# A change to a kernel

A Trainium2 kernel in raw Bass. Each change is traced through the code before it is run; then its result is given, and at the end why.

## The inputs

From the reference program:

~~~python
kernel_name = 'mk_xattn_seq_d4_seqx_r4_6c2546'
~~~

The reference program's inputs, by name, type and shape:

~~~text
x: float32 [16, 128, 256]
ctx_1024: float32 [16, 128, 256]
mask_BxS2_ik1: int32 [16, 128]
mask_1x1xSxS2_fk1: float32 [1, 1, 128, 128]
mask_Bx1x1xS2_fk0: float32 [16, 1, 1, 128]
mask_SxS_bk1: bool [128, 128]
L0_xattn_Wq: float32 [256, 256]
L0_xattn_Wk: float32 [256, 256]
L0_xattn_Wv: float32 [256, 256]
L0_xattn_Wo: float32 [256, 256]
L0_xattn_W1: float32 [256, 1024]
L0_xattn_b1: float32 [1024]
L0_xattn_W2: float32 [1024, 256]
L0_xattn_b2: float32 [256]
L0_xattn_ln1_g: float32 [256]
L0_xattn_ln1_b: float32 [256]
L0_xattn_ln2_g: float32 [256]
L0_xattn_ln2_b: float32 [256]
L1_xattn_ln1_g: float32 [256]
L1_xattn_ln1_b: float32 [256]
L1_xattn_ln2_g: float32 [256]
L1_xattn_ln2_b: float32 [256]
L1_xattn_ln3_g: float32 [256]
L1_xattn_ln3_b: float32 [256]
L1_xattn_a1_wq: float32 [256, 256]
L1_xattn_a1_wk: float32 [256, 256]
L1_xattn_a1_wv: float32 [256, 256]
L1_xattn_a1_wo: float32 [256, 256]
L1_xattn_a1_bo: float32 [256]
L1_xattn_a2_wq: float32 [256, 256]
L1_xattn_a2_wk: float32 [256, 256]
L1_xattn_a2_wv: float32 [256, 256]
L1_xattn_a2_wo: float32 [256, 256]
L1_xattn_a2_bo: float32 [256]
L1_xattn_ff_w1: float32 [256, 2048]
L1_xattn_ff_b1: float32 [2048]
L1_xattn_ff_w2: float32 [1024, 256]
L1_xattn_ff_b2: float32 [256]
L1_xattn_d_q1: float32 [1]
L1_xattn_d_k1: float32 [1]
L1_xattn_d_v1: float32 [1]
L1_xattn_d_w1: float32 [1]
L1_xattn_d_q2: float32 [1]
L1_xattn_d_k2: float32 [1]
L1_xattn_d_v2: float32 [1]
L1_xattn_d_w2: float32 [1]
L2_xattn_mha1_wq: float32 [256, 256]
L2_xattn_mha1_bq: float32 [256]
L2_xattn_mha1_wk: float32 [256, 256]
L2_xattn_mha1_bk: float32 [256]
L2_xattn_mha1_wv: float32 [256, 256]
L2_xattn_mha1_bv: float32 [256]
L2_xattn_mha1_wo: float32 [256, 256]
L2_xattn_mha1_bo: float32 [256]
L2_xattn_mha2_wq: float32 [256, 256]
L2_xattn_mha2_bq: float32 [256]
L2_xattn_mha2_wk: float32 [256, 256]
L2_xattn_mha2_bk: float32 [256]
L2_xattn_mha2_wv: float32 [256, 256]
L2_xattn_mha2_bv: float32 [256]
L2_xattn_mha2_wo: float32 [256, 256]
L2_xattn_mha2_bo: float32 [256]
L2_xattn_ffn_w1: float32 [256, 1024]
L2_xattn_ffn_b1: float32 [1024]
L2_xattn_ffn_w2: float32 [1024, 256]
L2_xattn_ffn_b2: float32 [256]
L2_xattn_ln1_g: float32 [256]
L2_xattn_ln1_b: float32 [256]
L2_xattn_ln2_g: float32 [256]
L2_xattn_ln2_b: float32 [256]
L2_xattn_ln3_g: float32 [256]
L2_xattn_ln3_b: float32 [256]
L3_xattn_ca_qw: float32 [256, 256]
L3_xattn_ca_qb: float32 [256]
L3_xattn_ca_kw: float32 [256, 256]
L3_xattn_ca_kb: float32 [256]
L3_xattn_ca_vw: float32 [256, 256]
L3_xattn_ca_vb: float32 [256]
L3_xattn_ca_ow: float32 [256, 256]
L3_xattn_ca_ob: float32 [256]
L3_xattn_sa_qw: float32 [256, 256]
L3_xattn_sa_qb: float32 [256]
L3_xattn_sa_kw: float32 [256, 256]
L3_xattn_sa_kb: float32 [256]
L3_xattn_sa_vw: float32 [256, 256]
L3_xattn_sa_vb: float32 [256]
L3_xattn_sa_ow: float32 [256, 256]
L3_xattn_sa_ob: float32 [256]
L3_xattn_w1: float32 [256, 1024]
L3_xattn_b1: float32 [1024]
L3_xattn_w2: float32 [1024, 256]
L3_xattn_b2: float32 [256]
L3_xattn_ln1_g: float32 [256]
L3_xattn_ln1_b: float32 [256]
L3_xattn_ln2_g: float32 [256]
L3_xattn_ln2_b: float32 [256]
L3_xattn_ln3_g: float32 [256]
L3_xattn_ln3_b: float32 [256]
~~~

## The kernel

This version passes the check below. Parts that the changes do not touch are left out, as marked.

~~~python
import concourse.bass as bass
from concourse import mybir
from contextlib import ExitStack
FP32 = mybir.dt.float32
BF16 = mybir.dt.bfloat16
ALU = mybir.AluOpType
ACT = mybir.ActivationFunctionType
AX = mybir.AxisListType
B, S, D, H, FF = 16, 128, 256, 16, 1024
DH = D // H
P = 128
C = D // P
G = 2
ST = 2
NG = B // (G * ST)
T = G * S
FC = FF // P
HC = H // C
HU = 4
US = HU * S
UJ = H // HU
U = G * UJ
MAGIC = 12582912.0
STEPS = [
    [("ctx", {}), ("stage", {}), ("tin", {}), ("local", {}), ("out", {"w": "Wo"}),
     ("norm", {"eps": 1e-5}), ("post", {"g": "L0_ln1_g", "b": "L0_ln1_b"}), ("tin", {"g": "L0_ln1_g", "b": "L0_ln1_b"}),
     ("bias", {"v": "L0_b2"}), ("ffn", {"w1": "W1", "b1": "L0_b1", "w2": "W2", "act": "relu"}),
     ("norm", {"eps": 1e-5}), ("post", {"g": "L0_ln2_g", "b": "L0_ln2_b"})],
    [("ctx", {}),
     ("norm", {"eps": 1e-5}), ("tin", {"g": "L1_ln1_g", "b": "L1_ln1_b"}), ("bias", {"v": "L1_a1_bo"}),
     ("att", {"w": "a1_w%s", "src": "self", "quant": 0}), ("out", {"w": "a1_wo"}),
     ("norm", {"eps": 1e-5}), ("tin", {"g": "L1_ln2_g", "b": "L1_ln2_b"}), ("bias", {"v": "L1_a2_bo"}),
     ("att", {"w": "a2_w%s", "src": "ctx", "quant": 1}), ("out", {"w": "a2_wo"}),
     ("norm", {"eps": 1e-5}), ("tin", {"g": "L1_ln3_g", "b": "L1_ln3_b"}), ("bias", {"v": "L1_ff_b2"}),
     ("ffn", {"w1": "ff_w1", "b1": "L1_ff_b1", "w2": "ff_w2", "act": "geglu"})],
    [("ctx", {}), ("stage", {}), ("tin", {}), ("bias", {"v": "L2_mha1_bo"}),
     ("att", {"w": "mha1_w%s", "src": "self", "b": "L2_mha1_b%s", "mask": "look"}), ("out", {"w": "mha1_wo"}),
     ("norm", {"eps": 1e-6}), ("post", {"g": "L2_ln1_g", "b": "L2_ln1_b"}), ("tin", {"g": "L2_ln1_g", "b": "L2_ln1_b"}),
     ("bias", {"v": "L2_mha2_bo"}),
     ("att", {"w": "mha2_w%s", "src": "ctx", "b": "L2_mha2_b%s", "mask": "pad"}), ("out", {"w": "mha2_wo"}),
     ("norm", {"eps": 1e-6}), ("post", {"g": "L2_ln2_g", "b": "L2_ln2_b"}), ("tin", {"g": "L2_ln2_g", "b": "L2_ln2_b"}),
     ("bias", {"v": "L2_ffn_b2"}), ("ffn", {"w1": "ffn_w1", "b1": "L2_ffn_b1", "w2": "ffn_w2", "act": "relu"}),
     ("norm", {"eps": 1e-6}), ("post", {"g": "L2_ln3_g", "b": "L2_ln3_b"})],
    [("ctx", {}),
     ("norm", {"eps": 1e-5}), ("tin", {"g": "L3_ln1_g", "b": "L3_ln1_b"}), ("bias", {"v": "L3_ca_ob"}),
     ("att", {"w": "ca_%sw", "src": "ctx", "b": "L3_ca_%sb"}), ("out", {"w": "ca_ow"}),
     ("norm", {"eps": 1e-5}), ("tin", {"g": "L3_ln2_g", "b": "L3_ln2_b"}), ("bias", {"v": "L3_sa_ob"}),
     ("att", {"w": "sa_%sw", "src": "self", "b": "L3_sa_%sb", "mask": "drop"}), ("out", {"w": "sa_ow"}),
     ("norm", {"eps": 1e-5}), ("tin", {"g": "L3_ln3_g", "b": "L3_ln3_b"}), ("bias", {"v": "L3_b2"}),
     ("ffn", {"w1": "w1", "b1": "L3_b1", "w2": "w2", "act": "gelu"})],
]
NL = len(STEPS)
def pieces_of(kind, arg):
    if kind == "att":
        return [("k", 1), ("q", 1), ("v", 1)]
    if kind == "local":
        return [("qk", 1), ("lv", 1)]
    if kind == "out":
        return [("ot", 2), ("y", 0), ("sum", 1)]
    if kind == "ffn":
        n = FC if arg["act"] == "geglu" else FC // 2
        return [(f"f{f}", 1 + (f == n - 1)) for f in range(n)] + [("y2", 0), ("sum", 1)]
    if kind == "norm":
        return [("norm", 1), ("scale", 2)]
    return [(kind, {"ctx": 0, "tin": 2, "stage": 2, "post": 0, "bias": 0}[kind])]
def events_of(kind, arg):
    ev = [kind]
    if kind in ("out", "ffn"):
        ev.append("yadd")
    if kind == "att" and "quant" in arg:
        ev.append("qatt")
    if kind == "ffn" and arg["act"] == "geglu":
        ev.append("geglu")
    if kind == "ffn":
        ev += ["hid"] * (FC if arg["act"] == "geglu" else FC // 2)
    if kind in ("att", "local"):
        ev.append("mix")
    return ev
KINDS = ["ctx", "stage", "norm", "tin", "bias", "local", "att", "qatt", "mix", "out", "ffn", "geglu", "hid", "yadd", "post"]
PER_PASS = {k: [sum(events_of(*s).count(k) for s in layer) for layer in STEPS] for k in KINDS}
PER_PASS["mix_phase"] = [ST * n for n in PER_PASS["mix"]]
PER_PASS["att_phase"] = [ST * n for n in PER_PASS["att"]]
PER_PASS["qatt_phase"] = [ST * n for n in PER_PASS["qatt"]]
PER_PASS["local_phase"] = [ST * n for n in PER_PASS["local"]]
PER_PASS["masked_phase"] = [ST * sum("mask" in arg for _, arg in layer) for layer in STEPS]
FROM_ONE = ("post", "yadd", "tin", "ffn",  "mix_phase", "att_phase", "local_phase")
BEFORE = {k: [(k in FROM_ONE) + NG * sum(PER_PASS[k][:n]) for n in range(NL + 1)] for k in PER_PASS}
def layer_plan(layer):
    n = {k: 0 for k in KINDS}
    plan, chain, spot = [], [], 0
    for kind, arg in STEPS[layer]:
        for piece, spots in pieces_of(kind, arg):
            chain.append((piece, spot, arg, dict(n)))
            spot += spots
        if kind in ("att", "local"):
            plan += [chain, (kind, arg, dict(n))]
            chain, spot = [], 0
        for e in events_of(kind, arg):
            n[e] += 1
    return plan + [chain]
PLAN = [layer_plan(layer) for layer in range(NL)]
def join(layer, after, end, start):
    last, first = PLAN[layer][-1], PLAN[after][0]
    spot_of = {piece: spot for piece, spot, _, _ in last}
    y2 = spot_of["y2"]
    kinds = [piece for piece, _, _, _ in first]
    if "stage" in kinds:
        at = {"ctx": spot_of["y"] + 2, "stage": y2 - 4}
    elif STEPS[layer][-1][0] == "ffn":
        at = {"ctx": spot_of["y"] + 2, "norm": y2 - 4, "scale": y2 - 3}
    else:
        y2 = last[-1][1] + 3
        at = {"ctx": spot_of["y"] + 2, "norm": y2 - 3, "scale": y2 - 2}
    tin = [spot for piece, spot, _, _ in first if piece == "tin"][0]
    pieces = [(at.get(piece, y2 + spot - tin), start, piece, arg, n) for piece, spot, arg, n in first]
    pieces += [(spot, end, piece, arg, n) for piece, spot, arg, n in last]
    return pieces
def together(mix, steps, pieces, late):
    spots = max(max(p[0] for p in pieces) + 1, steps - late) + late
    for i in range(spots):
        if i < steps:
            mix(i)
        for spot, emit, piece, arg, n in pieces:
            if spot == i - late:
                emit(piece, arg, n)
def layer_weights():
    def dd(names, pre):
        return [(n, pre + n, D, D) for n in names]
    return [
        dd(["Wq", "Wk", "Wv", "Wo"], "L0_xattn_") + [("W1", "L0_xattn_W1", D, FF), ("W2", "L0_xattn_W2", FF, D)],
        dd(["a1_wq", "a1_wk", "a1_wv", "a1_wo", "a2_wq", "a2_wk", "a2_wv", "a2_wo"], "L1_xattn_")
        + [("ff_w1", "L1_xattn_ff_w1", D, 2 * FF), ("ff_w2", "L1_xattn_ff_w2", FF, D)],
        dd(["mha1_wq", "mha1_wk", "mha1_wv", "mha1_wo", "mha2_wq", "mha2_wk", "mha2_wv", "mha2_wo"], "L2_xattn_")
        + [("ffn_w1", "L2_xattn_ffn_w1", D, FF), ("ffn_w2", "L2_xattn_ffn_w2", FF, D)],
        dd(["ca_qw", "ca_kw", "ca_vw", "ca_ow", "sa_qw", "sa_kw", "sa_vw", "sa_ow"], "L3_xattn_")
        + [("w1", "L3_xattn_w1", D, FF), ("w2", "L3_xattn_w2", FF, D)],
    ]
WEIGHTS = layer_weights()
COLUMNS = [("L0_ln1_g", D), ("L0_ln1_b", D), ("L0_b1", FF)] \
    + [(f"L1_ln{n}_{v}", D) for n in (1, 2, 3) for v in "gb"] + [("L1_ff_b1", 2 * FF)] \
    + [(f"L2_mha{n}_b{v}", D) for n in (1, 2) for v in "qk"] + [(f"L2_ln{n}_{v}", D) for n in (1, 2) for v in "gb"] \
    + [("L2_ffn_b1", FF)] \
    + [(f"L3_{n}_{v}b", D) for n in ("ca", "sa") for v in "qk"] + [(f"L3_ln{n}_{v}", D) for n in (1, 2, 3) for v in "gb"] \
    + [("L3_b1", FF)]
ROWS = ["L0_ln1_g", "L0_ln1_b", "L0_b2", "L0_ln2_g", "L0_ln2_b", "L1_a1_bo", "L1_a2_bo", "L1_ff_b2",
        "L2_mha1_bo", "L2_mha1_bv", "L2_ln1_g", "L2_ln1_b", "L2_mha2_bo", "L2_mha2_bv", "L2_ln2_g", "L2_ln2_b",
        "L2_ffn_b2", "L2_ln3_g", "L2_ln3_b", "L3_ca_ob", "L3_ca_vb", "L3_sa_ob", "L3_sa_vb", "L3_b2"]
DELTAS = ["d_q1", "d_k1", "d_v1", "d_w1", "d_q2", "d_k2", "d_v2", "d_w2"]
def program(nc, a, out):
    ctx = ExitStack()
    with ctx:
        def sb(name, shape, dt=FP32):
            return ctx.enter_context(nc.sbuf_tensor(name, shape, dt))
        def two(name, shape, dt=FP32):
            return [sb(f"{name}{st}", shape, dt) for st in range(ST)]
        def sem(name):
            return ctx.enter_context(nc.semaphore(name))
        w_slot = [sb("w_slot0", [P, C * 4 * 2 * D + 2 * C * FF]), sb("w_slot1", [P, C * 8 * D + C * 2 * FF + FC * D])]
        x_all = sb("x_all", [P, B, D])
        xn = two("xn", [P, G, D])
        ctx_in = two("ctx_in", [P, G, D])
        hT = two("hT", [P, C, T])
        cT = two("cT", [P, C, T])
        QT = two("QT", [P, C, T])
        KT = two("KT", [P, C, T])
        V = two("V", [P, G, H, DH + 1])
        O = two("O", [P, G, D])
        OT = two("OT", [P, C, T])
        QKb = two("QKb", [P, 2, C, T], BF16)
        QTb = [b[:, 0] for b in QKb]
        KTb = [b[:, 1] for b in QKb]
        xc = [b[:, :, :, :].rearrange("p a c t -> p (a c t)").bitcast(FP32).rearrange("p (g d) -> p g d", g=G) for b in QKb]
        Vb = two("Vb", [P, G, D], BF16)
        hid = sb("hid", [P, FC, T])
        gate = sb("gate", [P, 2, T])
        NP = 8
        NK = 4
        work = sb("work", [P, (NP + NK + 2) * US + US])
        ident = sb("ident", [P, P])
        ident_b = sb("ident_b", [P, P], BF16)
        own_head = sb("own_head", [P, HC])
        own_head_b = sb("own_head_b", [P, HC], BF16)
        vrows = sb("vrows", [P, P])
        vcols = sb("vcols", [P, P])
        vcols_q = sb("vcols_q", [P, P])
        rows = sb("rows", [P, len(ROWS), D])
        look = sb("look", [P, S])
        pad = sb("pad", [P, B, S])
        drop_in = sb("drop_in", [P, S], mybir.dt.uint8)
        drop = sb("drop", [P, S])
        live = sb("live", [P, 3])
        keep_in = sb("keep_in", [P, B], mybir.dt.int32)
        keep = sb("keep", [P, B])
        deltas = sb("deltas", [P, 8])
        rdeltas = sb("rdeltas", [P, 8])
        score_scale = sb("score_scale", [P, 2])
        out_scale = sb("out_scale", [P, 2])
        neg_half = sb("neg_half", [P, G])
# ... lines 199 to 206 left out
        oinv = sb("oinv", [P, G, H])
        prob = [work[:, US * n:US * (n + 1)] for n in range(NP)]
        KB = [work[:, US * (NP + n):US * (NP + 1 + n)] for n in range(NK)]
        PT = [work[:, US * (NP + NK + n):US * (NP + NK + 1 + n)] for n in range(2)]
        probb = [work[:, US * (NP + NK + 2) + US // 2 * n:US * (NP + NK + 2) + US // 2 * (n + 1)].bitcast(BF16) for n in range(2)]
        KBb = [k[:, 0:US // 2].bitcast(BF16) for k in KB]
        PTb = [p[:, 0:US // 2].bitcast(BF16) for p in PT]
        HALF = D * H // 2
        prodA, prodB, prodD = [work[:, HALF * n:HALF * (n + 1)] for n in range(3)]
        E = work[:, 3 * HALF:3 * HALF + G * D].rearrange("p (g d) -> p g d", g=G)
        V0 = [work[:, 3 * HALF + (1 + st) * G * D:3 * HALF + (2 + st) * G * D].rearrange("p (g d h) -> p g d h", g=G, h=H) for st in range(ST)]
        ps = ctx.enter_context(nc.psum_tensor("ps", [P, 8, 512], FP32))
        def bank(n, width=512):
            return ps[:, n, 0:width]
        one, other = bank(6), bank(7)
        once = """vrows_loaded rows_loaded small_loaded x_first x_rest stored waits_passed live_step
            ident_zeroed ident_ready own_set own_half own_ready consts_ready vcols_ps tables_ready
            KB_ready scores_ps masked max_ready shifted exp_ready sum_ready inv_ready winv_ready weighted rounded prob_ready
            PT_ps PT_ready o_ps oinv_ready o_ready
            A_low A_high E_low_ps E_high_ps E_max E_shift E_exp E_sum E_inv E_ready B_low B_high B_high_ps""".split()
        s = {n: sem(n) for n in once}
# ... lines 228 to 233 left out
        def use(kind, layer, g, k):
            n = PER_PASS[kind][layer]
            return g * n + (BEFORE[kind][layer] + k)
        def phase(kind, layer, g, mix, st):
            return use(kind + "_phase", layer, g, ST * mix + st)
        weight = []
        for layer in range(NL):
# ... lines 241 to 251 left out
        def col(name, c, table=vcols):
            return table[:, col_at[name][0] + c:col_at[name][0] + c + 1]
        def row(name):
            return rows[:, ROWS.index(name), :]
        def src_of(name):
            return a[name[0:3] + "xattn_" + name[3:]]
        def seq(g, st, j=0):
            return g * (ST * G) + (st * G + j)
        def x_of(g, st, j):
            return x_all[:, bass.ds(seq(g, st, j), 1), :]
        def tok(j):
            return slice(j * S, (j + 1) * S)
        def wait_apart(eng, signal, value):
            eng.wait_ge(signal, value)
            eng.sem_inc(s["waits_passed"], 1)
        def passes(eng, emit_mix, emit_piece, late, before_last=lambda layer: None):
            def chain(layer, g, st, number):
                return [(spot, emit_piece(layer, g, st), piece, arg, n) for piece, spot, arg, n in PLAN[layer][2 * number]]
            def joined(layer, g, after, st):
                return join(layer, after[0], emit_piece(layer, g, st), emit_piece(*after, st))
            def attend(layer, g, st, mix, pieces):
                kind, arg, n = PLAN[layer][2 * mix + 1]
                together(emit_mix(kind, layer, g, st, arg, n, mix), STEPS_OF[kind], pieces, late)
            def one_pass(layer, g, after):
                n_mix = len(PLAN[layer]) // 2
                for m in range(n_mix):
                    if m:
                        attend(layer, g, 0, m, chain(layer, g, 1, m))
                    attend(layer, g, 1, m, joined(layer, g, after, 0) if m == n_mix - 1 and after else chain(layer, g, 0, m + 1))
                if after:
                    attend(*after, 0, 0, joined(layer, g, after, 1))
                else:
                    together(None, 0, chain(layer, g, 1, n_mix), late)
            together(None, 0, chain(0, 0, 0, 0), late)
            attend(0, 0, 0, 0, chain(0, 0, 1, 0))
            for layer in range(NL):
                with eng.Fori(0, NG - 1) as g:
                    one_pass(layer, g, (layer, g + 1))
                before_last(layer)
                one_pass(layer, NG - 1, (layer + 1, 0) if layer + 1 < NL else None)
        N_SMALL = 4 + len(DELTAS)
        block = ctx.enter_context(nc.Block())
        @block.sync
        def _(sp):
# ... lines 296 to 299 left out
            def load_weights(layer):
                for name, arg, k, n in WEIGHTS[layer]:
                    done = w_att[layer] if n == D and k == D else w_ffn[layer]
                    sp.dma_start(weight[layer][name], a[arg].rearrange("(c p) n -> p c n", p=P)).then_inc(done, 16)
            def load_ctx(t, g):
                for st in range(ST):
                    sp.wait_ge(c[st]["ctx_ps"], t)
                    sp.dma_start(ctx_in[st][:, :, :], ctx_view[:, bass.ds(seq(g, st), G), :]).then_inc(c[st]["ctx_loaded"], 16)
# ... lines 308 to 340 left out
        ATT_LAG = {False: 2, True: 4}
        LATE = 1
        LOCAL_STEPS = {
# ... lines 344 to 348 left out
        STEPS_OF = {"att": U + ATT_LAG[True] + 1, "local": 7}
        PARTS = 2
        HP = H // PARTS
        def energy_parts(st, j, half, part):
            hs, x = slice(part * HP, (part + 1) * HP), DH // 2
            prod = (prodD if half else prodA)[:, part * HP * P:(part + 1) * HP * P].rearrange("p (h x y) -> p h x y", h=HP, x=x)
            qq = QT[st][:, j, :].rearrange("p (h d) -> p h d", h=H)[:, hs, half * x:(half + 1) * x].unsqueeze(3).broadcast_to([P, HP, x, DH])
            kk = KT[st][:, j, :].rearrange("p (h d) -> p h d", h=H)[:, hs, :].unsqueeze(2).broadcast_to([P, HP, x, DH])
            return prod, qq, kk
        def output_parts(st, j, half):
            x = DH // 2
            prod = (prodD if half else prodB).rearrange("p (y x h) -> p y x h", y=DH, x=x)
            e = E[:, j, half * P:(half + 1) * P].rearrange("p (x y) -> p y x", y=DH).unsqueeze(3).broadcast_to([P, DH, x, H])
            v = V0[st][:, j, :, :].unsqueeze(2).broadcast_to([P, DH, x, H])
            return prod, e, v
        @block.tensor
        def _(pe):
            def product(dst, lhsT, rhs, chunks):
                for k in range(chunks):
                    mm = pe.matmul(dst, lhsT(k), rhs(k), start=(k == 0), stop=(k == chunks - 1))
                return mm
            def emit_piece(layer, g, st):
                q = c[st]
                w = weight[layer]
                def turned(dst, src):
                    for m in range(C):
                        for j in range(G):
                            mm = pe.transpose(dst[:, m * T + j * S:m * T + (j + 1) * S], src[:, j, m * P:(m + 1) * P], ident[:, :])
                    return mm
                def emit(piece, arg, n):
                    if piece == "ctx":
                        pe.wait_ge(q["ctx_loaded"], 16 * (use("ctx", layer, g, 0) + 1))
# ... lines 381 to 417 left out
                    elif piece == "lv":
                        for j in range(G):
                            mm = product(other[:, j * D:(j + 1) * D], lambda k: cT[st][:, k, tok(j)], lambda k: w["Wv"][:, k, :], C)
                        mm.then_inc(q["lv_ps"], 1)
                    elif piece == "ot" and layer > 0:
                        if st == 1 and layer == NL - 1 and isinstance(g, int) and n["out"] == PER_PASS["out"][layer] - 1:
                            pe.wait_ge(c[0]["yadd_done"], G * BEFORE["yadd"][NL])
                        pe.wait_ge(s["o_ready"], G * (phase("mix", layer, g, n["mix"] - 1, st) + 1))
                        turned(one, O[st]).then_inc(q["ot_ps"], 1)
                    elif piece == "y":
# ... lines 428 to 431 left out
                    elif piece[0] == "f":
# ... lines 433 to 435 left out
                        if f == 0:
                            pe.wait_ge(q["hT_ready"], C * use("tin", layer, g, n["tin"]))
                            if layer < NL - 1 or not isinstance(g, int):
                                pe.wait_ge(q["ctx_ready"], use("ctx", layer, g, 0) + 2)
                        if arg["act"] == "geglu":
# ... lines 441 to 452 left out
                    elif piece == "y2":
# ... lines 454 to 456 left out
                        mm.then_inc(q["y_ps"], 1)
                return emit
            def emit_mix(kind, layer, g, st, arg, n, mix):
                q = c[st]
                if kind == "local":
                    lp = phase("local", layer, g, mix, st)
                    OT_ps = bank((4, 2)[st])
                    def energies(j):
                        for half, prod, ready, done in ((1, prodD, "A_high", "E_high_ps"), (0, prodA, "A_low", "E_low_ps")):
                            for h in range(H):
                                if h % HP == 0:
                                    pe.wait_ge(s[ready], PARTS * (G * (lp - 1) + j) + h // HP + 1)
                                mm = pe.matmul(bank(j)[:, half * P:(half + 1) * P], ident[:, :], prod[:, h * P:(h + 1) * P],
                                               start=(h == 0), stop=(h == H - 1))
                            mm.then_inc(s[done], 1)
                    def outputs(j):
                        for half, prod, ready, done in ((1, prodD, "B_high", "B_high_ps"), (0, prodB, "B_low", "o_ready")):
                            pe.wait_ge(s[ready], G * (lp - 1) + j + 1)
                            for d in range(DH):
                                mm = pe.matmul(OT_ps[:, half * T + j * S:half * T + (j + 1) * S], prod[:, d * P:(d + 1) * P], ident[:, :],
                                               start=(d == 0), stop=(d == DH - 1))
                            mm.then_inc(s[done], 1)
                    def step(i):
                        if i == 0:
                            pe.wait_ge(q["locV_ready"], use("local", layer, g, 0) + 1)
                            pe.wait_ge(q["yadd_done"], G * use("yadd", layer, g, 0))
                            pe.wait_ge(q["locQ_ready"], G * (use("local", layer, g, 0) + 1))
                        for f, j in LOCAL_STEPS["pe"].get(i, ()):
                            (energies if f == "E" else outputs)(j)
                    return step
                quant = "quant" in arg
                ap = phase("att", layer, g, mix, st)
                mp = phase("mix", layer, g, mix, st)
                q_at, k_at = (QTb[st], KBb) if quant else (QT[st], KB)
                eye, width = (ident_b, DH) if quant else (ident, DH + 1)
                lag = ATT_LAG[quant]
                def scores(u):
                    j, m = u // UJ, u % UJ // 2
                    if u == 0:
                        att = use("att", layer, g, n["att"])
                        pe.wait_ge(q["q_ready"], C * (att + 1))
                        pe.wait_ge(q["k_ready"], C * (att + 1))
                    if u == 1:
                        pe.wait_ge(q["v_ready"], G * (use("att", layer, g, n["att"]) + 1))
                    pe.wait_ge(s["KB_ready"], U * ap + u + 1)
                    pe.wait_ge(s["shifted"], U * ap + u - 1)
                    pe.matmul(bank(u % 2), q_at[:, m, tok(j)], k_at[u % NK], start=True, stop=True).then_inc(s["scores_ps"], 1)
                def turn(u):
                    if quant:
                        pe.wait_ge(s["prob_ready"], U * phase("qatt", layer, g, mix, st) + u + 1)
                    else:
                        pe.wait_ge(s["exp_ready"], U * ap + u + 1)
                    pe.wait_ge(s["PT_ready"], U * ap + u - 1)
                    for h in range(HU):
                        if quant:
                            mm = pe.transpose(bank(2 + u % 2).bitcast(BF16)[:, tok(h)], probb[u % 2][:, tok(h)], eye[:, :])
                        else:
                            mm = pe.transpose(bank(2 + u % 2)[:, tok(h)], prob[u % NP][:, tok(h)], eye[:, :])
                    mm.then_inc(s["PT_ps"], 1)
                def values(u):
                    j = u // UJ
                    pe.wait_ge(s["PT_ready"], U * ap + u + 1)
                    if u % UJ == 0:
                        pe.wait_ge(s["o_ready"], G * (mp - 1) + j + 1)
                    for h in range(HU):
                        hh = u % UJ * HU + h
                        rhs = Vb[st][:, j, hh * DH:(hh + 1) * DH] if quant else V[st][:, j, hh, :]
                        mm = pe.matmul(bank(4 + j)[:, hh * width:(hh + 1) * width], (PTb if quant else PT)[u % 2][:, tok(h)], rhs,
                                       start=True, stop=True)
                    mm.then_inc(s["o_ps"], 1)
                def step(i):
                    if i < U:
                        scores(i)
                    if 0 <= i - lag < U:
                        turn(i - lag)
                    if 0 <= i - lag - 1 < U:
                        values(i - lag - 1)
                return step
            def weights_there(layer):
                n_att = sum(1 for w in WEIGHTS[layer] if w[2] == D and w[3] == D)
                pe.wait_ge(w_att[layer], 16 * n_att)
                pe.wait_ge(w_ffn[layer], 16 * (len(WEIGHTS[layer]) - n_att))
# ... lines 539 to 546 left out
        def _(act):
            def emit_piece(layer, g, st):
                q = c[st]
                def emit(piece, arg, n):
                    if piece == "ctx":
                        act.wait_ge(q["ctx_ps"], use("ctx", layer, g, 0) + 1)
                        act.activation(cT[st].rearrange("p c t -> p (c t)"), one, ACT.Copy).then_inc(q["ctx_ready"], 1)
                    elif piece == "stage":
                        if layer == 0:
                            act.wait_ge(s["x_first"], 16)
                            if not isinstance(g, int) or g > 0:
                                act.wait_ge(s["x_rest"], 16)
                        else:
                            act.wait_ge(q["yadd_done"], G * use("yadd", layer - 1, g + 1, 0))
                        act.wait_ge(q["tin_ps"], use("tin", layer, g, 0))
                        act.activation(xc[st], x_all[:, bass.ds(seq(g, st), G), :], ACT.Copy).then_inc(q["xc_ready"], 1)
                    elif piece == "tin":
                        act.wait_ge(q["tin_ps"], use("tin", layer, g, n["tin"]) + 1)
                        for m in range(C):
                            if arg:
                                act.activation(hT[st][:, m, :], other[:, m * T:(m + 1) * T], ACT.Identity, bias=col(arg["b"], m),
                                               scale=col(arg["g"], m)).then_inc(q["hT_ready"], 1)
                            else:
                                act.activation(hT[st][:, m, :], other[:, m * T:(m + 1) * T], ACT.Copy).then_inc(q["hT_ready"], 1)
                    elif piece == "q" and "quant" not in arg:
                        act.wait_ge(q["q_ps"], use("att", layer, g, n["att"]) + 1)
                        for m in range(C):
                            act.activation(QT[st][:, m, :], one[:, m * T:(m + 1) * T], ACT.Identity, scale=float(DH) ** -0.5,
                                           bias=col(arg["b"] % "q", m, vcols_q)).then_inc(q["q_ready"], 1)
                    elif piece == "k" and "quant" not in arg:
                        act.wait_ge(q["k_ps"], use("att", layer, g, n["att"]) + 1)
                        for m in range(C):
                            act.activation(KT[st][:, m, :], other[:, m * T:(m + 1) * T], ACT.Identity,
                                           bias=col(arg["b"] % "k", m)).then_inc(q["k_ready"], 1)
                    elif piece == "qk":
                        for j in range(G):
                            b = bank((4, 2)[st] + j)
                            act.wait_ge(q["qk_ps"], G * use("local", layer, g, 0) + j + 1)
                            act.activation(KT[st][:, j, :], b[:, D:2 * D], ACT.Copy, scale=keep[:, bass.ds(seq(g, st, j), 1)])\
                                .then_inc(q["locK_ready"], 1)
                            act.activation(QT[st][:, j, :], b[:, 0:D], ACT.Copy).then_inc(q["locQ_ready"], 1)
                    elif piece == "lv":
                        act.wait_ge(q["lv_ps"], use("local", layer, g, 0) + 1)
                        act.activation(V0[st], other.rearrange("p (g h d) -> p g d h", g=G, h=H), ACT.Copy).then_inc(q["locV_ready"], 1)
                    elif piece == "ot":
                        if layer == 0:
                            act.wait_ge(s["o_ready"], G * (phase("mix", layer, g, n["mix"] - 1, st) + 1))
                            src = bank((4, 2)[st])
                        else:
                            act.wait_ge(q["ot_ps"], use("out", layer, g, n["out"]) + 1 - BEFORE["out"][1])
                            src = one
                        act.activation(OT[st].rearrange("p c t -> p (c t)"), src, ACT.Copy).then_inc(q["ot_ready"], 1)
                    elif piece[0] == "f":
                        f = int(piece[1:])
                        k = use("ffn", layer, g, n["ffn"])
                        b = one if f % 2 == 0 else other
                        if arg["act"] == "geglu":
                            kg = use("geglu", layer, g, 0)
                            act.wait_ge(q["hid_ps"], use("hid", layer, g, 0) + f + 1)
                            if f >= 2:
                                act.wait_ge(q["hid_ready"], FC * k + f - 1)
                            act.activation(gate[:, f % 2, :], b[:, 0:T], ACT.Gelu, bias=col(arg["b1"], FC + f)).then_inc(q["gate_ready"], 1)
                        else:
                            act.wait_ge(q["hid_ps"], use("hid", layer, g, 0) + f + 1)
                            for e in range(2):
                                m = 2 * f + e
                                act.activation(hid[:, m, :], b[:, e * T:(e + 1) * T], ACT.Relu if arg["act"] == "relu" else ACT.Gelu,
                                               bias=col(arg["b1"], m)).then_inc(q["hid_ready"], 1)
                return emit
            def emit_mix(kind, layer, g, st, arg, n, mix):
                if kind == "local":
                    lp = phase("local", layer, g, mix, st)
                    def step(i):
                        for j in LOCAL_STEPS["act"].get(i, ()):
                            act.wait_ge(s["E_shift"], G * (lp - 1) + j + 1)
                            act.activation(E[:, j, :], E[:, j, :], ACT.Exp).then_inc(s["E_exp"], 1)
                    return step
                quant = "quant" in arg
                ap = phase("att", layer, g, mix, st)
                lag = ATT_LAG[quant]
                def step(i):
                    if i < U:
                        act.wait_ge(s["shifted"], U * ap + i + 1)
                        scale = score_scale[:, arg["quant"]:arg["quant"] + 1] if quant else 1.0
                        act.activation(prob[i % NP], prob[i % NP], ACT.Exp, scale=scale).then_inc(s["exp_ready"], 1)
                    u = i - lag + 1
                    if quant and 0 <= u < U:
                        act.wait_ge(s["rounded"], U * phase("qatt", layer, g, mix, st) + u + 1)
                        act.wait_ge(s["PT_ps"], U * ap + u - 1)
                        act.activation(probb[u % 2], prob[u % NP], ACT.Copy, bias=-MAGIC).then_inc(s["prob_ready"], 1)
                    u = i - lag
                    if 0 <= u < U:
                        act.wait_ge(s["o_ps"], U * ap + u - 1)
                        act.wait_ge(s["PT_ps"], U * ap + u + 1)
                        if quant:
                            act.activation(PTb[u % 2], bank(2 + u % 2).bitcast(BF16)[:, 0:US], ACT.Copy).then_inc(s["PT_ready"], 1)
                        else:
                            act.activation(PT[u % 2], bank(2 + u % 2), ACT.Copy).then_inc(s["PT_ready"], 1)
                return step
            act.wait_ge(s["tables_ready"], 1)
            passes(act, emit_mix, emit_piece, LATE)
        @block.vector
        def _(dve):
            def emit_piece(layer, g, st):
                q = c[st]
                def quantise(dst, scratch, src, delta, at, done, count):
                    dve.tensor_scalar(scratch, src, rdeltas[:, delta:delta + 1], -128.0, ALU.mult, ALU.max).then_inc(q["quant_a"], 1)
                    dve.wait_ge(q["quant_a"], at + 1)
                    dve.tensor_scalar(scratch, scratch, 127.0, MAGIC, ALU.min, ALU.add).then_inc(q["quant_b"], 1)
                    dve.wait_ge(q["quant_b"], at + 1)
                    dve.tensor_scalar(dst, scratch, MAGIC, None, ALU.subtract).then_inc(done, count)
                def emit(piece, arg, n):
                    if piece == "norm":
                        k = use("norm", layer, g, n["norm"])
                        if n["yadd"]:
                            dve.wait_ge(q["yadd_done"], G * use("yadd", layer, g, n["yadd"]))
                        else:
                            dve.wait_ge(q["yadd_done"], G * use("yadd", layer - 1, g + 1, 0))
                        if n["post"]:
                            wait_apart(dve, q["post_done"], G * use("post", layer, g, n["post"]))
                        else:
                            wait_apart(dve, q["post_done"], G * use("post", max(layer - 1, 0), g + 1 if layer else g, 0))
                        for j in range(G):
                            dve.bn_stats(stats[st][:, j, :], x_of(g, st, j)).then_inc(q["stats_ready"], 1)
                        for j in range(G):
                            wait_apart(dve, q["stats_ready"], G * k + j + 1)
                            dve.bn_aggr(meanvar[st][:, j, :], stats[st][:, j, :]).then_inc(q["moments_ready"], 1)
                    elif piece == "scale":
                        dve.wait_ge(q["tin_ps"], use("tin", layer, g, n["tin"]))
                        dve.wait_ge(q["post_done"], G * use("post", layer, g, n["post"]))
                        dve.wait_ge(q["rstd_ready"], use("norm", layer, g, n["norm"]) + 1)
                        for j in range(G):
                            dve.tensor_scalar(xn[st][:, j, :].unsqueeze(1), x_of(g, st, j), meanvar[st][:, j, 0:1], rstd[st][:, j:j + 1],
                                              ALU.subtract, ALU.mult).then_inc(q["xn_ready"], 1)
                    elif piece == "sum":
                        b = one if "act" in arg else other
                        dve.wait_ge(q["y_ps"], use("yadd", layer, g, n["yadd"]))
                        if n["bias"]:
                            dve.wait_ge(q["bias_done"], G * use("bias", layer, g, n["bias"]))
                        else:
                            dve.wait_ge(q["xc_ready"], use("stage", layer, g, n["stage"]))
                        xs = x_all[:, bass.ds(seq(g, st), G), :]
                        dve.tensor_tensor(xs, b.rearrange("p (g d) -> p g d", g=G), xs, ALU.add).then_inc(q["yadd_done"], G)
                    elif piece in ("q", "k", "v") and "quant" in arg:
                        att = use("att", layer, g, n["att"])
                        d = 4 * arg["quant"] + "qkv".index(piece)
                        at = 3 * use("qatt", layer, g, n["qatt"]) + "kqv".index(piece)
                        dve.wait_ge(q[piece + "_ps"], att + 1)
                        if piece == "v":
                            quantise(Vb[st].rearrange("p g d -> p (g d)"), O[st].rearrange("p g d -> p (g d)"), other, d, at, q["v_ready"], G)
                        else:
                            dst, scratch, b = (QTb[st], QT[st], one) if piece == "q" else (KTb[st], KT[st], other)
                            quantise(dst.rearrange("p c t -> p (c t)"), scratch.rearrange("p c t -> p (c t)"), b, d, at,
                                     q[piece + "_ready"], C)
                    elif piece == "v":
                        att = use("att", layer, g, n["att"])
                        dve.wait_ge(q["v_ps"], att + 1)
                        for j in range(G):
                            dve.tensor_tensor(V[st][:, j, :, 0:DH], other[:, j * D:(j + 1) * D].rearrange("p (h d) -> p h d", h=H),
                                              row(arg["b"] % "v").rearrange("p (h d) -> p h d", h=H), ALU.add).then_inc(q["v_ready"], 1)
                    elif piece[0] == "f" and arg["act"] == "geglu":
                        f = int(piece[1:])
                        b = one if f % 2 == 0 else other
                        dve.wait_ge(q["gate_ready"], FC * use("geglu", layer, g, 0) + f + 1)
                        dve.scalar_tensor_tensor(out=hid[:, f, :], in0=b[:, T:2 * T], scalar=col(arg["b1"], f), in1=gate[:, f % 2, :],
                                                 op0=ALU.add, op1=ALU.mult).then_inc(q["hid_ready"], 1)
                return emit
            def local_mix(layer, g, st, mix):
                q = c[st]
                lp = phase("local", layer, g, mix, st)
                kl = use("local", layer, g, 0)
                def energies(j):
                    dve.wait_ge(q["locK_ready"], G * kl + j + 1)
                    dve.wait_ge(q["locQ_ready"], G * kl + j + 1)
                    if j == 0:
                        dve.wait_ge(s["B_high_ps"], G * lp)
                    else:
                        dve.wait_ge(s["E_high_ps"], G * (lp - 1) + j)
                    for part in range(PARTS):
                        out_, qq, kk = energy_parts(st, j, 1, part)
                        dve.tensor_tensor(out_, qq, kk, ALU.mult).then_inc(s["A_high"], 1)
                def softmax(j):
                    e = E[:, j, :].rearrange("p (x y) -> p x y", x=DH)
                    e_ps = bank(j)[:, 0:D].rearrange("p (x y) -> p x y", x=DH)
                    dve.wait_ge(s["E_high_ps"], G * (lp - 1) + j + 1)
                    dve.wait_ge(s["E_low_ps"], G * lp + j + 1)
                    dve.tensor_reduce(rowmax[:, j, :], e_ps, AX.X, ALU.max).then_inc(s["E_max"], 1)
                    dve.wait_ge(s["E_max"], G * (lp - 1) + j + 1)
                    dve.wait_ge(s["o_ready"], G * (lp - 1) + j + 1)
                    dve.tensor_tensor(e, e_ps, rowmax[:, j, :].unsqueeze(2).broadcast_to([P, DH, DH]), ALU.subtract)\
                        .then_inc(s["E_shift"], 1)
                def weights(j):
                    e = E[:, j, :].rearrange("p (x y) -> p x y", x=DH)
                    dve.wait_ge(s["E_exp"], G * (lp - 1) + j + 1)
                    dve.tensor_reduce(rowsum[:, j, :], e, AX.X, ALU.add).then_inc(s["E_sum"], 1)
                    dve.wait_ge(s["E_sum"], G * (lp - 1) + j + 1)
                    dve.reciprocal(rowinv[:, j, :], rowsum[:, j, :]).then_inc(s["E_inv"], 1)
                    dve.wait_ge(s["E_inv"], G * (lp - 1) + j + 1)
                    dve.tensor_tensor(e, e, rowinv[:, j, :].unsqueeze(2).broadcast_to([P, DH, DH]), ALU.mult)\
                        .then_inc(s["E_ready"], 1)
                def outputs(j):
                    dve.wait_ge(s["E_ready"], G * (lp - 1) + j + 1)
                    dve.wait_ge(q["locV_ready"], kl + 1)
                    if j == 0:
                        dve.wait_ge(s["E_high_ps"], G * lp)
                    else:
                        dve.wait_ge(s["B_high_ps"], G * lp + j)
                    dve.tensor_tensor(*output_parts(st, j, 1), ALU.mult).then_inc(s["B_high"], 1)
                def step(i):
                    for f, j in LOCAL_STEPS["dve"].get(i, ()):
                        {"A": energies, "S": softmax, "W": weights, "B": outputs}[f](j)
                return step
            def emit_mix(kind, layer, g, st, arg, n, mix):
                if kind == "local":
                    return local_mix(layer, g, st, mix)
                quant, masked = "quant" in arg, "mask" in arg
                ap = phase("att", layer, g, mix, st)
                lag = ATT_LAG[quant]
                qp = phase("qatt", layer, g, mix, st) if quant else None
                if masked:
                    vp = use("masked_phase", layer, g, (ST * mix if PER_PASS["masked_phase"][layer] > ST else 0) + st)
                def shift(u):
                    j = u // UJ
                    sc = bank(u % 2).rearrange("p (h k) -> p h k", h=HU)
                    pr = prob[u % NP].rearrange("p (h k) -> p h k", h=HU)
                    mx = rowmax[:, u % 2, 0:HU]
                    dve.wait_ge(s["scores_ps"], U * ap + u + 1)
                    dve.wait_ge(s["PT_ps"], U * ap + u + 1 - NP)
                    if masked:
                        if arg["mask"] == "pad":
# ... lines 777 to 782 left out
                    dve.tensor_reduce(mx, sc, AX.X, ALU.max).then_inc(s["max_ready"], 1)
                    dve.wait_ge(s["max_ready"], U * ap + u + 1)
                    dve.tensor_tensor(pr, sc, mx.unsqueeze(2).broadcast_to([P, HU, S]), ALU.subtract).then_inc(s["shifted"], 1)
                def sums(u):
                    dw = 4 * arg["quant"] + 3
                    pr = prob[u % NP].rearrange("p (h k) -> p h k", h=HU)
                    dve.wait_ge(s["exp_ready"], U * ap + u + 1)
                    dve.tensor_reduce(rowsum[:, u % 2, 0:HU], pr, AX.X, ALU.add).then_inc(s["sum_ready"], 1)
                    dve.wait_ge(s["sum_ready"], U * qp + u + 1)
                    dve.reciprocal(rowinv[:, u % 2, 0:HU], rowsum[:, u % 2, 0:HU]).then_inc(s["inv_ready"], 1)
                    dve.wait_ge(s["inv_ready"], U * qp + u + 1)
                    if u >= 2:
                        dve.wait_ge(s["weighted"], U * qp + u - 1)
                    dve.tensor_scalar(winv[:, u % 2, :], rowinv[:, u % 2, 0:HU], rdeltas[:, dw:dw + 1], None, ALU.mult)\
                        .then_inc(s["winv_ready"], 1)
                def round_weights(u):
                    dve.wait_ge(s["weighted"], U * qp + u + 1)
                    dve.tensor_scalar(prob[u % NP], prob[u % NP], 255.0, MAGIC, ALU.min, ALU.add).then_inc(s["rounded"], 1)
                def outputs(j):
                    dve.wait_ge(s["o_ps"], U * ap + UJ * (j + 1))
                    if quant:
                        dve.tensor_scalar(O[st][:, j, :], bank(4 + j)[:, 0:D], out_scale[:, arg["quant"]:arg["quant"] + 1], None, ALU.mult)\
# ... lines 805 to 810 left out
                    inv = oinv[:, j, :].unsqueeze(2).broadcast_to([P, H, DH])
                    if masked and arg["mask"] == "drop":
                        dve.scalar_tensor_tensor(out=O[st][:, j, :].rearrange("p (h d) -> p h d", h=H), in0=o[:, :, 0:DH],
                                                 scalar=live[:, 2:3], in1=inv, op0=ALU.mult, op1=ALU.mult).then_inc(s["o_ready"], 1)
# ... lines 815 to 817 left out
                def step(i):
                    if i < U:
                        shift(i)
                    if quant and 0 <= i - 1 < U:
                        sums(i - 1)
                    if quant and 0 <= i - 2 < U:
                        round_weights(i - 2)
                    u = i - lag - 1
                    if 0 <= u < U and u % UJ == UJ - 1:
                        outputs(u // UJ)
                return step
# ... lines 829 to 842 left out
            for n in range(2):
                dve.tensor_scalar(score_scale[:, n:n + 1], deltas[:, 4 * n:4 * n + 1], deltas[:, 4 * n + 1:4 * n + 2], float(DH) ** -0.5,
                                  ALU.mult, ALU.mult)
                dve.tensor_tensor(out_scale[:, n:n + 1], deltas[:, 4 * n + 2:4 * n + 3], deltas[:, 4 * n + 3:4 * n + 4], ALU.mult)
# ... lines 847 to 853 left out
        def _(pool):
            def emit_piece(layer, g, st):
                q = c[st]
                def emit(piece, arg, n):
                    if piece == "norm":
                        k = use("norm", layer, g, n["norm"])
                        wait_apart(pool, q["moments_ready"], G * (k + 1))
                        pool.tensor_scalar(vareps[st][:, :], meanvar[st][:, :, 1], arg["eps"], None, ALU.add).then_inc(q["eps_added"], 1)
                        pool.wait_ge(q["eps_added"], k + 1)
                        pool.tensor_tensor(rstd[st][:, :], vareps[st][:, :], neg_half[:, :], ALU.pow).then_inc(q["rstd_ready"], 1)
                    elif piece == "post":
                        k = use("post", layer, g, n["post"])
                        xs = x_all[:, bass.ds(seq(g, st), G), :]
                        wait_apart(pool, q["xn_ready"], G * use("norm", layer, g, n["norm"]))
                        pool.tensor_tensor(xs, xn[st][:, :, :], row(arg["g"]).unsqueeze(1).broadcast_to([P, G, D]), ALU.mult)\
                            .then_inc(q["scaled_in"], 1)
                        wait_apart(pool, q["scaled_in"], k)
                        pool.tensor_tensor(xs, xs, row(arg["b"]).unsqueeze(1).broadcast_to([P, G, D]), ALU.add).then_inc(q["post_done"], G)
                    elif piece == "bias":
                        if n["norm"]:
                            pool.wait_ge(q["xn_ready"], G * use("norm", layer, g, n["norm"]))
                        else:
                            pool.wait_ge(q["xc_ready"], use("stage", layer, g, n["stage"]))
                        wait_apart(pool, q["post_done"], G * (use("post", layer, g, n["post"]) if n["post"] else
                                                              use("post", layer - 1, g + 1, 0)))
                        xs = x_all[:, bass.ds(seq(g, st), G), :]
                        pool.tensor_tensor(xs, xs, row(arg["v"]).unsqueeze(1).broadcast_to([P, G, D]), ALU.add).then_inc(q["bias_done"], G)
                return emit
            def emit_mix(kind, layer, g, st, arg, n, mix):
                q = c[st]
                if kind == "local":
                    lp = phase("local", layer, g, mix, st)
                    kl = use("local", layer, g, 0)
                    def energies(j):
                        pool.wait_ge(q["locK_ready"], G * kl + j + 1)
                        pool.wait_ge(q["locQ_ready"], G * kl + j + 1)
                        pool.wait_ge(s["E_low_ps"], G * lp + j)
                        for part in range(PARTS):
                            out_, qq, kk = energy_parts(st, j, 0, part)
                            pool.tensor_tensor(out_, qq, kk, ALU.mult).then_inc(s["A_low"], 1)
                    def outputs(j):
                        pool.wait_ge(s["E_ready"], G * (lp - 1) + j + 1)
                        pool.wait_ge(q["locV_ready"], kl + 1)
                        pool.wait_ge(s["o_ready"], G * lp + j)
                        pool.tensor_tensor(*output_parts(st, j, 0), ALU.mult).then_inc(s["B_low"], 1)
                    def step(i):
                        for f, j in LOCAL_STEPS["pool"].get(i, ()):
                            (energies if f == "A" else outputs)(j)
                    return step
                quant = "quant" in arg
                ap = phase("att", layer, g, mix, st)
                own = own_head_b if quant else own_head
                def spread(u):
                    j, m, half = u // UJ, u % UJ // 2, u % 2
                    if u == 0 and layer == 1 and mix == 0 and st == 0 and isinstance(g, int):
                        pool.wait_ge(s["o_ready"], G * phase("mix", layer, g, mix, st))
                    if u == 0:
                        pool.wait_ge(q["k_ready"], C * (use("att", layer, g, n["att"]) + 1))
                    pool.wait_ge(s["scores_ps"], U * ap + u + 1 - NK)
                    keys = (KTb if quant else KT)[st][:, m, tok(j)].unsqueeze(1).broadcast_to([P, HU, S])
                    pool.tensor_tensor((KBb if quant else KB)[u % NK].rearrange("p (h k) -> p h k", h=HU), keys,
                                       own[:, half * HU:(half + 1) * HU].unsqueeze(2).broadcast_to([P, HU, S]), ALU.mult)\
                        .then_inc(s["KB_ready"], 1)
                def weigh(u):
                    pr = prob[u % NP].rearrange("p (h k) -> p h k", h=HU)
                    pool.wait_ge(s["winv_ready"], U * phase("qatt", layer, g, mix, st) + u + 1)
                    pool.tensor_tensor(pr, pr, winv[:, u % 2, :].unsqueeze(2).broadcast_to([P, HU, S]), ALU.mult).then_inc(s["weighted"], 1)
                def step(i):
                    for u in (range(3) if i == 0 else range(i + 2, min(i + 3, U))):
                        spread(u)
                    if quant and 0 <= i - 1 < U:
                        weigh(i - 1)
                return step
# ... lines 927 to 944 left out
            pool.wait_ge(s["consts_ready"], ST)
            for name in ("scores_ps", "KB_ready", "max_ready", "shifted", "exp_ready", "PT_ps", "PT_ready", "o_ps"):
                pool.sem_inc(s[name], U)
            for name in ("o_ready", "E_low_ps", "B_high_ps"):
# ... lines 949 to 957 left out
INS = ["x", "ctx_1024", "mask_BxS2_ik1", "mask_1x1xSxS2_fk1", "mask_Bx1x1xS2_fk0", "mask_SxS_bk1"] \
    + [w[1] for layer in WEIGHTS for w in layer] \
    + sorted({n[0:3] + "xattn_" + n[3:] for n in [c[0] for c in COLUMNS] + ROWS}) + ["L1_xattn_" + d for d in DELTAS]
def kernel(**inputs):
# ... lines 962 to 966 left out
    for name in INS:
# ... lines 968 to 972 left out
        args[name] = nc.dram_tensor(f"in_{name}", v.shape, mybir.dt.from_np(v.dtype), kind="ExternalInput").ap()
    out = nc.dram_tensor("out", (B, S, D), FP32, kind="ExternalOutput").ap()
# ... lines 975 to 978 left out
~~~

## The check

Each version is built for the chip and then run in the instruction-level simulator with its race detector on. The run must end, and the outputs must be finite and agree with the reference within bounds. A version can fail by a data race, a semaphore race, a deadlock, NaN or inf, wrong values, a read of memory that it has not written, or a refusal by the build. The simulator fills memory that was never written with NaN and refuses most reads of bytes that still belong to an earlier tile.

## Change 1, to the kernel above

~~~diff
--- before.py
+++ after.py
@@ -50,13 +50,14 @@
      ("ffn", {"w1": "w1", "b1": "L3_b1", "w2": "w2", "act": "gelu"})],
 ]
 NL = len(STEPS)
+OT_Y = 1
 def pieces_of(kind, arg):
     if kind == "att":
         return [("k", 1), ("q", 1), ("v", 1)]
     if kind == "local":
         return [("qk", 1), ("lv", 1)]
     if kind == "out":
-        return [("ot", 2), ("y", 0), ("sum", 1)]
+        return [("ot", OT_Y), ("y", 0), ("sum", 1)]
     if kind == "ffn":
         n = FC if arg["act"] == "geglu" else FC // 2
         return [(f"f{f}", 1 + (f == n - 1)) for f in range(n)] + [("y2", 0), ("sum", 1)]
@@ -118,10 +119,13 @@
 def together(mix, steps, pieces, late):
     spots = max(max(p[0] for p in pieces) + 1, steps - late) + late
     for i in range(spots):
+        for spot, emit, piece, arg, n in pieces:
+            if piece == "ot" and spot == i:
+                emit(piece, arg, n)
         if i < steps:
             mix(i)
         for spot, emit, piece, arg, n in pieces:
-            if spot == i - late:
+            if piece != "ot" and spot == i - late:
                 emit(piece, arg, n)
 def layer_weights():
     def dd(names, pre):
@@ -625,15 +629,6 @@
                 ap = phase("att", layer, g, mix, st)
                 lag = ATT_LAG[quant]
                 def step(i):
-                    if i < U:
-                        act.wait_ge(s["shifted"], U * ap + i + 1)
-                        scale = score_scale[:, arg["quant"]:arg["quant"] + 1] if quant else 1.0
-                        act.activation(prob[i % NP], prob[i % NP], ACT.Exp, scale=scale).then_inc(s["exp_ready"], 1)
-                    u = i - lag + 1
-                    if quant and 0 <= u < U:
-                        act.wait_ge(s["rounded"], U * phase("qatt", layer, g, mix, st) + u + 1)
-                        act.wait_ge(s["PT_ps"], U * ap + u - 1)
-                        act.activation(probb[u % 2], prob[u % NP], ACT.Copy, bias=-MAGIC).then_inc(s["prob_ready"], 1)
                     u = i - lag
                     if 0 <= u < U:
                         act.wait_ge(s["o_ps"], U * ap + u - 1)
@@ -642,6 +637,15 @@
                             act.activation(PTb[u % 2], bank(2 + u % 2).bitcast(BF16)[:, 0:US], ACT.Copy).then_inc(s["PT_ready"], 1)
                         else:
                             act.activation(PT[u % 2], bank(2 + u % 2), ACT.Copy).then_inc(s["PT_ready"], 1)
+                    u = i - lag + 1
+                    if quant and 0 <= u < U:
+                        act.wait_ge(s["rounded"], U * phase("qatt", layer, g, mix, st) + u + 1)
+                        act.wait_ge(s["PT_ps"], U * ap + u - 1)
+                        act.activation(probb[u % 2], prob[u % NP], ACT.Copy, bias=-MAGIC).then_inc(s["prob_ready"], 1)
+                    if i < U:
+                        act.wait_ge(s["shifted"], U * ap + i + 1)
+                        scale = score_scale[:, arg["quant"]:arg["quant"] + 1] if quant else 1.0
+                        act.activation(prob[i % NP], prob[i % NP], ACT.Exp, scale=scale).then_inc(s["exp_ready"], 1)
                 return step
             act.wait_ge(s["tables_ready"], 1)
             passes(act, emit_mix, emit_piece, LATE)
~~~

### Trace

1. Hunks in order.
 - `OT_Y = 1` and `("ot", OT_Y)`: y, sum and all later pieces of a chain move one spot earlier.
 - `together`: "ot" is emitted before `mix(i)` at `spot == i`, without `late`, on every engine. On PE it touches bank 6 (`one`), `O`, `o_ready`, `ot_ps`; on ACT it touches `OT` and `ot_ready`.
 - ACT att `step`: order becomes PT copy, then `probb`, then Exp. It touches `PT`, `probb`, `prob`, banks 2/3 and `PT_ready`, `prob_ready`, `exp_ready`.

2. ACT order, quant, lag 4, U = 8. Could a PT copy at the head of a step wait on an Exp placed behind it? At i=4 the copy u=0 waits `PT_ps` 8ap+1. PE step 4 issues `scores(4)` first, which needs `shifted` 8ap+3, i.e. shift(2). DVE reaches it after sums(0), which needs exp(0) from ACT step 0. turn(0) needs prob_ready(0), made in ACT step 3 (u = 3-4+1). Both are earlier. `probb` u=1 in step 4 needs rounded(1), DVE step 3; sums(2) in that step needs exp(2), ACT step 2. At i=11 the copy u=7 needs prob_ready(7), ACT step 10. No cycle.

3. ACT order, lag 2. At i=2 copy u=0 needs turn(0), which needs exp(0), and scores(2), which needs shift(0). At i=9 copy u=7 needs exp(7), step 7. `probb[u % 2]` is still guarded by `PT_ps` U*ap+u-1, and `PT[u % 2]` by `o_ps` U*ap+u-1. The hunk keeps each wait with its instruction, and here those waits by themselves cover what each instruction reads and writes, so it closes.

4. `y` at spot 1: does it overwrite `other` before V has been read? For an att mix, `mix(1)` runs `scores(1)`, which waits `v_ready` G*(att+1), before pieces at spot 1. The wait in `if u == 1` closes this for bank 7, given a PE `late` of 0 or more.

5. ACT's `ot` at layer 0, before `mix(0)`: it waits `o_ready` and reads `bank((4, 2)[st])`. The producing PE outputs are already issued by the earlier mix, and the ACT exps they need are issued too. It does not wait on anything behind it.

6. PE's `ot` before `mix(0)`: who used bank 6 last? In the att pieces, q's product is in `one`: ACT reads `one[:, m * T:(m + 1) * T]`, or DVE's `quantise(..., b, ...)` with b = `one`. That reader signals `q_ready`. The printed PE wait on it is in `scores(0)`: `pe.wait_ge(q["q_ready"], C * (att + 1))`. Before the change `mix(0)` came first, so `turned(one, O[st])` stood behind that wait. Now it stands in front of it.

7. Numbers for layer 1. The layer 0 last chain is now ot 0, y/sum 1, norm 2, scale 3, post/tin 5, bias/f0 7, f1 8, f2 9, f3 10, y2 12. The layer 1 first chain is ctx/norm 0, scale 1, tin 3, bias/k 5, q 6, v 7. `join` puts q at 12+6-3 = 15 and v at 16. These stream 1 pieces run beside `attend(1, 0, 0, 0)`, whose last quant `outputs(1)` is at i = 12. The next call is `attend(..., 1, 0, chain(..., 0, 1))`, with `ot` of stream 0 at spot 0.

8. PE waits there for `o_ready` G*(phase+1) of stream 0, reached by DVE at step 12, before DVE takes q at spot 15. So PE can finish q and v and write `one` by transposes while DVE still has to read, or is reading, q's PSUM. DVE's q read is not ahead of any event that this wait requires.

9. Is `o_ready` a cover in the float layers? Layer 2 chain 1 has q at spot 8, on ACT at i = 9, after that step's PT copy u=7. That copy releases values(7), then `outputs(1)` and `o_ready`. The two ACT reads of `one` follow it in the queue and nothing in that path waits for them. Same gap.

10. Could v close it? PE's v piece is in the left-out lines. v writes `other`, whose previous reader is k's, so bank reuse alone calls only for `k_ready`. In the quant case k precedes q on DVE, so `k_ready` does not cover q. An unseen `q_ready` wait there would be the only cover, and the printed lines do not show one.

11. Other users of `one`: the last pass for stream 1 keeps `yadd_done` before `ot`, so that one stays guarded. The engines run unsynchronised, and the Trainium skill's PSUM page treats a TensorE write and a VectorE or ScalarE access to one bank and quadrant at once as a collision, with overwritten or wrong data. A deadlock is not indicated, since every wait is met by earlier work.

12. Forecast: the ACT reorder and the y shift hold. The early `ot` loses the `q_ready` wait that kept it off bank 6, so the race detector is expected to report PE's transpose write against the q reader, first on the way from layer 0 into layer 1. Wrong values would come only after that.

Verdict before the run: it fails with a data race (chance of passing: 13 in 100).

### Result

The version failed with a data race.

~~~text
PsumBankConflict: PSUM bank conflict (core 0): DVE READ(ps) and the earlier PE WRITE(ps) both use PSUM bank 6, partitions 0-31, and nothing orders them: the earlier instruction is PE instruction #1621 and engine DVE is only synchronized with PE instructions through #1613.
Prior Instruction I-1467 :  PE Matmult out=[dt.float32@ps_set+3456:[[4096, 128], [1, 128]]] in=[dt.float32@ident_set:[[128, 128], [1, 128]], dt.float32@O0_set+384:[[512, 128], [1, 128]]] start_tensor_calc=True stop_tensor_calc=True is_transpose=True tile_size=(128, 128) tile_position=(0, 0)  update:S[ot_ps0]++1
Current Instruction I-9111 : DVE TensorScalarPtr wait:S[q_ps1]>=1 out=[dt.float32@QT1_set:[[512, 128], [1, 512]]] in=[dt.float32@ps_set+3072:[[4096, 128], [1, 512]], dt.float32@rdeltas_set:[[8, 128], [1, 1]], -128] op0=AluOpType.mult reverse0=False op1=AluOpType.max reverse1=False apply_transpose=False is_tensor_scalar_addr=False is_scalar_tensor_tensor=False is_tensor_tensor_scan=False negate_second_output=False  update:S[quant_a1]++1
~~~

## Trying a fix

Steps 6 to 8 of the trace found this fault. PE's transpose of `O0` into `ps_set+3456`, updating `ot_ps0`, lies in bank 6. DVE's `q` instruction, waiting on `q_ps1`, reads from `ps_set+3072`. The early `ot` needs the other stream's `q_ready`.

~~~diff
--- before.py
+++ after.py
@@ -427,4 +427,6 @@
                         if st == 1 and layer == NL - 1 and isinstance(g, int) and n["out"] == PER_PASS["out"][layer] - 1:
                             pe.wait_ge(c[0]["yadd_done"], G * BEFORE["yadd"][NL])
+                        else:
+                            pe.wait_ge(c[1 - st]["q_ready"], C * use("att", layer, g, n["att"] + st))
                         pe.wait_ge(s["o_ready"], G * (phase("mix", layer, g, n["mix"] - 1, st) + 1))
                         turned(one, O[st]).then_inc(q["ot_ps"], 1)
~~~

The wait puts every paired `ot` behind both readers of bank 6. Stream 0 needs `n["att"]` finished attentions of stream 1; stream 1 needs one more of stream 0, whose q is already emitted. The count continues across groups and layers. The last `ot` has no further q and keeps `yadd_done`. All signals come from earlier calls, so no cycle is expected. The main risk is a second fault in left-out lines after the y shift. Chance of passing: 85 in 100.

The patched version passed the check.

The run confirms that the build, the race detector and the value comparison accept the wait; the patched version was not run on a chip. The patch cures the fault: `c[1 - st]["q_ready"]` covers the quantised and the float layers. It keeps `OT_Y = 1`, the ACT order and the early `ot`, and gives up only running the transposes before q has been read. `scores(0)` still asks for the same count. The words "finished attentions" before the run are false: `q_ready` rises as q is read out of bank 6, so the wait counts the other stream's q pieces that have been read, and the last of them belongs to the attention that `mix(0)` is about to start. No hunk was tested alone.

## Why change 1 failed

The rule is from the Trainium skill's PSUM page: accesses to one bank and quadrant by two engines need an order between them, whatever the columns. Before the change `mix(0)` stood ahead of "ot" in PE's queue, so the wait in `scores(0)` for `C * (att + 1)` also guarded the transposes.

On a chip the fault does harm too: nothing orders the write after the read, so q's product can be overwritten, or both engines meet in one bank and quadrant, which the PSUM page calls a collision.

The trace in hindsight. The forecast was right. Steps 6 to 8 decided it: the lost `q_ready` wait, q's spot after step 12, and bank 6. Step 7 is false in its numbers, and step 8 repeats spot 15: the layer 0 chain goes on after y2 with norm 13, scale 14 and post 16, and `join` takes the branch with `y2 = last[-1][1] + 3` = 19, so q is at 22 and v at 23. The argument holds, since q is even further behind step 12. U = 8 and 13 mix steps are right. Step 10 rested on the left-out v piece; the message settles that nothing there orders this pair. Step 9's gap in the float layers was not run by itself; the patched version puts the `q_ready` wait before "ot" there too. The ACT reorder and `OT_Y = 1` remain in the patched version, which bears out steps 2 to 5 in the simulator.

To carry over. When a piece is moved ahead of a step on an in-order engine, list the waits inside that step that also guarded what the piece reads or writes, here `q_ready` for PSUM bank 6, and give the piece each one that nothing else supplies.
